# A change to a kernel

A Trainium2 kernel in raw Bass. Each change is traced through the code before it is run; then its result is given, and at the end why.

## The inputs

From the reference program:

~~~python
kernel_name = 'mk_flamingo_gated_d1_seqx_r4_ce8df3'
~~~

The reference program's inputs, by name, type and shape:

~~~text
x: float32 [4, 512, 512]
ctx_1024: float32 [4, 512, 256]
g_xattn: float32 [1]
g_ffn: float32 [1]
L0_xattn_in_proj_w: float32 [512, 256]
L0_xattn_conv_w: float32 [512, 4]
L0_xattn_conv_b: float32 [512]
L0_xattn_x_proj_w: float32 [48, 512]
L0_xattn_dt_proj_w: float32 [512, 16]
L0_xattn_dt_proj_b: float32 [512]
L0_xattn_A_log: float32 [512, 16]
L0_xattn_D: float32 [512]
L0_ffn_gate_w: float32 [16, 512]
L0_ffn_w13: float32 [16, 704, 512]
L0_ffn_w2: float32 [16, 512, 352]
L0_ffn_sw13: float32 [1408, 512]
L0_ffn_sw2: float32 [512, 704]
~~~

## The kernel

This version passes the check below. Parts that the changes do not touch are left out, as marked.

~~~python
from contextlib import ExitStack
import concourse.bass as bass
from concourse import mybir
F32 = mybir.dt.float32
F32R = mybir.dt.float32r
I32 = mybir.dt.int32
U32 = mybir.dt.uint32
ALU = mybir.AluOpType
ACT = mybir.ActivationFunctionType
AX = mybir.AxisListType
P = 128
NB, L, H = 4, 512, 512
DM, DI, DS, DR, DC = 256, 512, 16, 16, 4
J = DI // P
TC = L // P
KC = DM // P
E, TOPK, I = 16, 6, 352
NX = E + 2
HK = H // P
IP = 384
IK = IP // P
WCOLS = HK * 2 * I + IK * H
W2AT = HK * 2 * I
ROW = H + NX + 2
TOKENS = NB * L
TT = TOKENS // P
NS = 2 * TT
ROUTED = TOPK * TT + E
TILES = NS + ROUTED
NT = TILES + 8
NR = E * TT + 16
TC1 = (NB - 1) * TC
SHARE = WCOLS // 2
PEELED = NS - 1
AHEAD = 5
EARLY = 4
DTP, BP, CP, XP = 0, 32, 64, 80
# ... lines 38 to 65 stand in the diff
    late = 2 if kind in ("xlt", "gate") else 1 if kind == "szt" else 0
    return at % 2, (q + late) * USES[at % 2] + at // 2
def batch_steps(work, b):
    first, last = isinstance(b, int) and b < 1, isinstance(b, int) and b >= NB - 1
    scanned = not isinstance(b, int) or 0 <= b < NB
    out = []
    for n in range(DS):
# ... lines 73 to 79 stand in the diff
            elif scanned or (whose == "both" and not (isinstance(b, int) and b < 0)):
                out.append((kind, b, i))
            else:
                out.append(("skip", b, (kind, i)))
    return out
def stage_a(eng, work, handlers, between=None):
    def run(b):
        for kind, q, i in batch_steps(work, b):
            if kind in handlers:
                handlers[kind](q, i)
    run(-1)
    if between:
        between()
    for b in range(NB):
        run(b)
def mamba_moe(nc, x, ctxT, g_x, g_f, inT, convw, convb, xpT, dtwT, dtb, alog, dvec,
              gateT, wall, ident_d, iota_d, tri_d, ones_d, reset_d, steps_d, tile_d, ids_d, trash_d, out):
    rows_d = nc.dram_tensor("token_rows", (TOKENS + P, ROW), F32, kind="Internal").ap()
    acc_d = nc.dram_tensor("sums", (TOKENS + P, H), F32, kind="Internal").ap()
    list_d = nc.dram_tensor("token_lists", (P * NR, 1), I32, kind="Internal").ap()
# ... lines 100 to 102 left out
    rows_v = rows_d[0:TOKENS, :].rearrange("(b c p) h -> b p c h", p=P, c=TC)
    with ExitStack() as ctx:
        def alloc(stack, name, shape, dt=F32):
            return stack.enter_context(nc.sbuf_tensor(name, shape, dt))
        def sem(name):
            return ctx.enter_context(nc.semaphore(name))
        banks = [ctx.enter_context(nc.psum_tensor(f"bank{i}", [P, 512], F32)) for i in range(8)]
        ysum, dbu, misc = banks[0:4], banks[4:6], banks[6:8]
        ident = alloc(ctx, "ident", [P, P])
        sel = alloc(ctx, "sel", [P, E, TT])
        ids = alloc(ctx, "ids", [P, NS], I32)
# ... lines 114 to 116 left out
        reset = alloc(ctx, "reset", [P, E, TT])
        steps = alloc(ctx, "steps", [P, TT])
        tileno = alloc(ctx, "tileno", [P, 2, NT])
        iotab = alloc(ctx, "iotab", [P, E])
        xt = alloc(ctx, "xt", [P, 4, ROW])
        choice = alloc(ctx, "choice", [P, TT, TOPK])
        mem = ExitStack()
        delta0 = alloc(mem, "delta0", [P, J, L])
        duT0 = alloc(mem, "duT0", [P, TC, DI])
# ... lines 126 to 132 stand in the diff
        xd = alloc(mem, "xd", [XP, L])
        dtw = alloc(mem, "dtw", [DR, DI])
        dskm = alloc(mem, "dskm", [P, J, P])
        gt = alloc(mem, "gt", [P, 2, TC, DI])
        dA = alloc(mem, "dA", [P, 8, L])
        crow = alloc(mem, "crow", [P, 4, L])
        delta1 = alloc(mem, "delta1", [P, J, L])
        duT1 = alloc(mem, "duT1", [P, TC, DI])
        u1 = alloc(mem, "u1", [P, J, L])
        hs = alloc(mem, "hs", [P, 4, L])
        hc = alloc(mem, "hc", [P, 4, L])
        xlT = alloc(mem, "xlT", [P, TC, HK, P])
        szT = alloc(mem, "szT", [P, TC, H])
        delta, duT, u = (delta0, delta1), (duT0, duT1), (u0, u1)
# ... lines 147 to 160 left out
        zero = alloc(mem, "zero", [P, ROW])
        xrow = alloc(mem, "xrow", [P, 2, TC, H])
        sz = xt[:, :, 0:L]
# ... lines 164 to 169 left out
        nmr2 = alloc(mem, "nmr2", [P, TC])
        du = alloc(mem, "du", [P, J, L])
        y = du
        btn = alloc(mem, "btn", [P, TC, DS])
        btc = alloc(mem, "btc", [P, TC, DS])
# ... lines 175 to 181 stand in the diff
        sm = alloc(mem, "sm", [P, TC])
        rsm = alloc(mem, "rsm", [P, TC])
# ... lines 184 to 192 stand in the diff
        mem.close()
        wraw = alloc(ctx, "wraw", [P, WCOLS])
        w = alloc(ctx, "w", [P, 4 * WCOLS], F32R)
        sg = alloc(ctx, "sg", [P, 2, I])
        am = alloc(ctx, "am", [P, 2, IP])
        ys = alloc(ctx, "ys", [P, 4, H])
        cc = alloc(ctx, "cc", [P, 2])
        slot = alloc(ctx, "slot", [P, NT])
        xh = alloc(ctx, "xh", [P, 2, H], F32R)
        xl = alloc(ctx, "xl", [P, 2, H], F32R)
        ah = alloc(ctx, "ah", [P, 2, IP], F32R)
        al = alloc(ctx, "al", [P, 2, IP], F32R)
        upto = alloc(ctx, "upto", [P, E, TC1])
        rank = alloc(ctx, "rank", [P, E, TC1])
        ranki = alloc(ctx, "ranki", [P, E, TC1], I32)
        lowi = alloc(ctx, "lowi", [P, E, TC1], I32)
        highi = alloc(ctx, "highi", [P, E, TC1], I32)
        place = alloc(ctx, "place", [P, E, TC1])
# ... lines 211 to 235 left out
        full = [sem("misc_full0"), sem("misc_full1")]
# ... lines 237 to 250 left out
        raised = sem("raised")
# ... lines 252 to 254 left out
        st_done = sem("st_done")
        delta_done = sem("delta_done")
# ... lines 257 to 266 left out
        dskm_done = sem("dskm_done")
        x2_done = sem("x2_done")
        xadd_done = sem("xadd_done")
        bag2_done = sem("bag2_done")
        rstd2_done = sem("rstd2_done")
# ... lines 272 to 277 stand in the diff
        wh_done = sem("wh_done")
        wl_done = sem("wl_done")
        loaded = [sem(f"loaded{i}") for i in range(4)]
        gathered = [sem(f"gathered{i}") for i in range(4)]
# ... lines 282 to 288 stand in the diff
        counts_read = sem("counts_read")
        pos_ready = sem("pos_ready")
        epi_full = sem("epi_full")
        epi_gone = sem("epi_gone")
        listed = sem("listed")
# ... lines 294 to 311 left out
        GATE_STEPS = 15
        N_CONST = 13
        N_PLAN = 7
        def at_least(eng, s, v):
            if isinstance(v, int) and v <= 0:
                return
            eng.wait_ge(s, v)
        waited = {e: sem(f"waited_{e}") for e in ("sp", "act", "dve", "pe", "pool")}
        def apart(eng, s, v, who):
            at_least(eng, s, v)
            if not isinstance(v, int):
                eng.sem_inc(waited[who], 1)
        def through(t, s):
            return 16 * (t // 4 + 1) if isinstance(t, int) else 4 * t + 16 - 4 * s
        def rows_in(eng, t, s, m, who):
            if isinstance(t, int) and t < NS:
                eng.wait_ge(loaded[s], 16 * (t // 4 + 1))
# ... lines 329 to 338 left out
        def _(sp):
# ... lines 340 to 345 left out
            with nc.allow_non_contiguous_dma(reason="per-channel vectors of 512 values"):
                for dst, src in consts:
                    sp.dma_start(dst[:], src).then_inc(const_in, 16)
                sp.wait_ge(zero_done, 1)
                sp.dma_start(rows_d[TOKENS:TOKENS + P, :], zero[:]).then_inc(rows_stored, 16)
                sp.dma_start(acc_d[TOKENS:TOKENS + P, :], zero[:, 0:H]).then_inc(base_stored, 16)
                sp.dma_start(list_d.rearrange("(p t) a -> p (t a)", p=P), trash_d).then_inc(blank_in, 16)
            def load(q, _):
# ... lines 354 to 356 left out
                sp.dma_start(ctxt[:], ctxT[bass.ds(q, 1)].rearrange("a (k p) t -> p (a k) t", p=P)).then_inc(ctx_in, 16)
            def xrow_(q, _):
# ... lines 359 to 361 left out
                sp.dma_start(xrow[:, bass.ds(q % 2, 1)].rearrange("p a c h -> p (a c) h"),
                             x_rows[bass.ds(q, 1)].rearrange("a p c h -> p (a c) h")).then_inc(xrow_in, 16)
            def xproj(q, _):
                bank, m = use("xproj", 0, q)
                apart(sp, gone[bank], m + 1, "sp")
                sp.dma_start(c_d[bass.ds(q, 1)].rearrange("a n t -> (a n) t"), xd[CP:CP + DS, :]).then_inc(cd_stored, 16)
            def c_row(b, n):
                if n == 0:
                    apart(sp, cd_stored, 16 * (b + 1), "sp")
                apart(sp, hc_done, (b * DS + n - 3) * J, "sp")
                src = c_d[bass.ds(b, 1), n, :].rearrange("a t -> (a t)")
                sp.dma_start(crow[:, n % 4, :], src.partition_broadcast(P)).then_inc(crow_in[n % 4], 16)
            def step(b, n):
                if n + 3 < DS:
                    c_row(b, n + 3)
                elif b < NB - 1:
                    c_row(b + 1, n + 3 - DS)
                if b == NB - 1 and n == 2:
                    sp.wait_ge(dA_done, b * DS * J)
                    sp.wait_ge(g_done, b * DS)
                    sp.wait_ge(summed, (b - 1) * DS * J + J)
                    fetch(0)
                if b == NB - 1 and n == DS - 1:
                    bank, m = use("szt", 3, b)
                    sp.wait_ge(full[bank], m + 1)
                    for t in range(4):
                        x_load(t)
                    fetch(1)
# ... lines 390 to 399 stand in the diff
                for dst, src in ((ids[:], ids_d), (tri[:], tri_d), (ones[:], ones_d),
                                 (reset[:], reset_d), (steps[:], steps_d), (tileno[:], tile_d), (iotab[:], iota_d)):
                    sp.dma_start(dst, src).then_inc(plan_in, 16)
            def fetch(e):
# ... lines 404 to 422 stand in the diff
            with sp.Fori(3, NX) as e:
                fetch(e)
            sp.wait_ge(meta_ready, 2)
            tiles = tiles_but_12(sp) + 12
            for s in range(4):
                apart(sp, added[s], 4 * tiles, "sp")
            sp.dma_start(out.rearrange("b s h -> (b s) h"), acc_d[0:TOKENS, :]).then_inc(copied, 16)
            sp.wait_ge(copied, 16)
        @block.scalar
        def _(act):
# ... lines 433 to 437 left out
            def evacuate(stage, i, q, dst, cols, parts=P):
                bank, m = use(stage, i, q)
                apart(act, full[bank], m + 1, "act")
                nc.scalar.copy(dst, misc[bank][0:parts, 0:cols]).then_inc(gone[bank], 1)
            def rstd_(b, _):
                own = not (isinstance(b, int) and b == NB)
# ... lines 444 to 456 left out
            def inproj(q, j):
                bank, m = use("inproj", j, q)
                act.wait_ge(full[bank], m + 1)
                if j == 0:
                    at_least(act, summed, (q - 2) * DS * J + J)
                nc.scalar.activation(u[q % 2][:, j, :], misc[bank][:], ACT.Copy, scale=cw[:, j, 3:4]).then_inc(tap_done, 1)
# ... lines 463 to 468 left out
            def siluz(b, _):
                apart(act, nmr_done, b + 1, "act")
                if b > 0:
                    bank, m = use("szt", 3, b - 1)
                    act.wait_ge(full[bank], m + 1)
# ... lines 474 to 476 left out
            def xproj(q, _):
                at_least(act, cd_stored, 16 * q)
                if not (isinstance(q, int) and q == 0):
                    bank, m = use("bt", 0, q - 1)
                    act.wait_ge(full[bank], m + 1)
                evacuate("xproj", 0, q, xd[:], L, XP)
            def bt(q, _):
                evacuate("bt", 0, q, btn[:].rearrange("p c n -> p (c n)"), TC * DS)
            def decay(q, j):
# ... lines 486 to 489 left out
                nc.scalar.activation(du[:, j, :], misc[bank][:], ACT.Abs, bias=dtbias[:, j:j + 1]).then_inc(gone[bank], 1)
                act.wait_ge(gone[bank], m + 1)
                nc.scalar.activation(du[:, j, :], du[:, j, :], ACT.Exp, scale=-1.0).then_inc(se_done, 1)
            def softplus(q, _):
                at_least(act, delta_done, J * q)
                for j in range(J):
                    act.wait_ge(se_done, J * q + j + 1)
                    nc.scalar.activation(sw[:, j, :], du[:, j, :], ACT.Ln, bias=one[:]).then_inc(sw_done, 1)
            def norm(b, _):
                act.wait_ge(nmr2_done, b + 1)
                act.wait_ge(rows_stored, 16 * (b + 1))
                for t in range(TC):
                    nc.scalar.activation(rowb[:, t, 0:H], xrow[:, b % 2, t, :], ACT.Identity, bias=nmr2[:, t:t + 1],
                                         scale=rstd2[:, t:t + 1]).then_inc(norm_done, 1)
            def dut(q, j):
                bank, m = use("dut", j, q)
                apart(act, full[bank], m + 1, "act")
                nc.scalar.copy(duT[q % 2][:, :, j * P:(j + 1) * P],
                               misc[bank][:].rearrange("p (c t) -> p c t", t=P)).then_inc(gone[bank], 1)
            def szt(b, t):
                bank, m = use("szt", t, b)
                act.wait_ge(full[bank], m + 1)
                at_least(act, y_done, TC * (b - 1) + t + 1)
                nc.scalar.activation(szT[:, t, :], misc[bank][:], ACT.Copy, scale=tgx[:, 0:1]).then_inc(gone[bank], 1)
                act.sem_inc(szt_done, 1)
            def step(b, n):
# ... lines 516 to 533 left out
                if b == NB - 1 and n == 7:
                    act.wait_ge(delta_done, J * NB)
                    act.wait_ge(summed, (b - 1) * DS * J + J)
                    split_high(0, 0)
            def xlt(b, t):
                evacuate("xlt", t, b, xlT[:, t, :, :].rearrange("p k m -> p (k m)"), H)
            def gate(b, _):
                bank, m = use("gate", 0, b)
                act.wait_ge(gone[bank], m + 1)
                nc.scalar.activation(ex[:], lgs[:], ACT.Exp).then_inc(exp_done, 1)
# ... lines 544 to 617 left out
        def _(pool):
            def step(b, n):
                pool.wait_ge(crow_in[n % 4], 16 * (b * (DS // 4) + n // 4 + 1))
                for j in range(J):
                    i = (b * DS + n) * J + j
                    pool.wait_ge(scanned, i + 1)
                    at_least(pool, summed, i - 3)
                    nc.gpsimd.tensor_tensor(hc[:, j, :], hs[:, j, :], crow[:, n % 4, :], ALU.mult).then_inc(hc_done, 1)
                if b == NB - 1 and n >= 8:
                    if n == 8:
                        pool.wait_ge(wh_done, 2)
                        pool.wait_ge(delta_done, J * NB)
# ... lines 630 to 632 left out
            def low_piece(e, k, pieces):
                size, base = WCOLS // pieces, (e % 2) * 2 * WCOLS
                at = k * size
                low = nc.gpsimd.tensor_tensor(w[:, base + WCOLS + at:base + WCOLS + at + size], wraw[:, at:at + size],
                                              w[:, base + at:base + at + size], ALU.subtract)
                if k == pieces - 1:
                    low.then_inc(wl_done, 1)
            def x2_(b, t):
                pool.wait_ge(y_done, TC * b + t + 1)
                nc.gpsimd.tensor_tensor(xrow[:, b % 2, t, :], y[:, t, :], xrow[:, b % 2, t, :], ALU.add).then_inc(xadd_done, 1)
# ... lines 643 to 648 stand in the diff
                apart(pool, wh_done, 2 * (e + 1), "pool")
                nc.gpsimd.tensor_tensor(columns(w, at + WCOLS, WCOLS), wraw[:], columns(w, at, WCOLS), ALU.subtract).then_inc(wl_done, 1)
            def gather(t, s):
                apart(pool, xt_turned, t - 3, "pool")
                apart(pool, cc_done, t - 3, "pool")
                apart(pool, gid_done, t + 1, "pool")
                pool.indirect_dma_start(xt[:, s, :], None, rows_d[:, :],
                                        bass.IndirectOffsetOnAxis(ap=gid[:, s:s + 1], axis=0)).then_inc(gathered[s], 16)
# ... lines 657 to 659 left out
            def add(t, s):
                apart(pool, ys_done, t + 1, "pool")
                which = ids[:, t:t + 1] if isinstance(t, int) and t < NS else aid[:, s:s + 1]
                if not (isinstance(t, int) and t < NS):
                    apart(pool, aid_done, t + 1, "pool")
                pool.indirect_dma_start(acc_d[:, :], bass.IndirectOffsetOnAxis(ap=which, axis=0), ys[:, s, :], None,
                                        compute_op=ALU.add).then_inc(added[s], 16)
            def list_tokens(i):
# ... lines 668 to 671 left out
                if i == TC1 * TOPK // 4:
                    pool.wait_ge(pos_ready, 2)
                for c in range(4 * i, 4 * i + 4):
                    chunk = c % TC1 if c < TC1 * TOPK else TC1 + (c - TC1 * TOPK) % TC
                    pool.indirect_dma_start(list_d[:, :], bass.IndirectOffsetOnAxis(ap=posi[:, c:c + 1], axis=0),
                                            ids[:, chunk:chunk + 1], None).then_inc(listed, 16)
            def next_weights(t):
                e = pool.value_load(meta[0:1, 2, bass.ds(t, 1)], min_val=0, max_val=NX - 1)
                with pool.If(e > 0):
                    split_low(e)
            def expert_starts(t, k):
                first = pool.value_load(meta[0:1, 3, bass.ds(t, 1)], min_val=0, max_val=1)
                with pool.If(first > 0):
                    all_added(t, k)
            for t in range(TC):
                x2_(NB - 1, t)
# ... lines 688 to 693 stand in the diff
                    split_low(2)
                    all_added(t, 0)
                if t == TC1:
                    pool.wait_ge(base_stored, 16 * (NB + 1))
                add(t, t % 4)
# ... lines 699 to 702 left out
                if t + 1 < TT * TOPK // 4:
                    list_tokens(t + 1)
                elif t + 1 == TT * TOPK // 4:
                    pool.wait_ge(listed, 16 * TOPK * TT)
# ... lines 707 to 709 left out
            with pool.Fori(0, groups - 2) as i:
                for k in range(4):
                    t = 4 * i + NS + k
                    gather(t + AHEAD, (k + AHEAD) % 4)
                    next_weights(t)
                    expert_starts(t, k)
                    add(t, k)
            rest = tiles_but_12(pool) + 4
            for k in range(8):
                if k + AHEAD < 8:
                    gather(rest + k + AHEAD, (k + AHEAD) % 4)
                next_weights(rest + k)
                expert_starts(rest + k, k % 4)
                add(rest + k, k % 4)
        @block.vector
        def _(dve):
            nc.vector.memset(eps[:], LN_EPS)
            nc.vector.memset(one[:], 1.0).then_inc(setup_dve, 1)
# ... lines 728 to 733 stand in the diff
            dve.wait_ge(setup_dve, 3)
            nc.vector.tensor_scalar(rowb[:, :, H:H + 2], rowb[:, :, H:H + 2], tgf[:, 0:1], None,
                                    ALU.mult).then_inc(setup_dve, 1)
            def stats(q, _):
                apart(dve, xrow_in, 16 * (q + 1), "dve")
                if not (isinstance(q, int) and q == 0):
                    apart(dve, siluz_done, J * q, "dve")
                for c in range(TC):
                    nc.vector.bn_stats(bst[:, c, :], xrow[:, bass.ds(q % 2, 1), c, :].rearrange("p a h -> p (a h)")).then_inc(bst_done, 1)
# ... lines 743 to 746 left out
            def nmr_(b, _):
                if b > 0:
                    dve.wait_ge(rstd2_done, b)
                    at_least(dve, norm_done, TC * (b - 1))
                    nc.vector.scalar_tensor_tensor(out=nmr2[:], in0=bag2[:, :, 0], scalar=-1.0, in1=rstd2[:],
                                                   op0=ALU.mult, op1=ALU.mult).then_inc(nmr2_done, 1)
                if b < NB:
                    dve.wait_ge(rstd_done, b + 1)
                    nc.vector.scalar_tensor_tensor(out=nmr[:], in0=bag[:, :, 0], scalar=-1.0, in1=rstd[:],
                                                   op0=ALU.mult, op1=ALU.mult).then_inc(nmr_done, 1)
            def inproj(q, j):
                bank, m = use("inproj", j, q)
                dve.wait_ge(tap_done, J * q + j + 1)
                uj = u[q % 2][:, j, :]
                for k in (2, 1, 0):
                    late = 3 - k
                    if late > 1:
                        dve.wait_ge(conv_done, 2 * (J * q + j) + late - 1)
                    nc.vector.scalar_tensor_tensor(out=uj[:, late:L], in0=misc[bank][:, 0:L - late], scalar=cw[:, j, k:k + 1],
                                                   in1=uj[:, late:L], op0=ALU.mult, op1=ALU.add).then_inc(conv_done if k else gone[bank], 1)
            def row(a, q, j):
                return a[:, bass.ds(q % 2, 1), j, :].rearrange("p a t -> p (a t)")
            def dt(q, j):
                bank, m = use("dt", j, q)
                if j == 0:
                    if not (isinstance(q, int) and q < 2):
                        apart(dve, dA_done, (q - 1) * DS * J, "dve")
                dve.wait_ge(full[bank], m + 1)
                nc.vector.tensor_scalar(delta[q % 2][:, j, :], misc[bank][:], dtbias[:, j:j + 1], 0.0, ALU.add, ALU.max).then_inc(floor_done, 1)
            def delta_(q, j):
# ... lines 777 to 787 stand in the diff
            def step(b, n):
                for j in range(J):
                    i = (b * DS + n) * J + j
                    dve.wait_ge(dA_done, i + 1)
                    dve.wait_ge(turned, i + 1)
                    at_least(dve, hc_done, i - 3)
                    nc.vector.tensor_tensor_scan(hs[:, j, :], dA[:, 4 * (n % 2) + j, :], dbu[j % 2][:], 0.0,
                                                 ALU.mult, ALU.add).then_inc(scanned, 1)
            def y_(b, _):
                if b == NB - 1:
                    bank, m = use("szt", 3, b)
                else:
                    bank, m = use("dut", 3, b + 1)
                dve.wait_ge(full[bank], m + 1)
                bank, m = use("szt", 3, b)
                dve.wait_ge(gone[bank], m + 1)
                dve.wait_ge(summed, (b + 1) * DS * J)
                for t in range(TC):
                    nc.vector.tensor_tensor(y[:, t, :], ysum[t][:], szT[:, t, :], ALU.mult).then_inc(y_done, 1)
            def x2_(b, t):
                dve.wait_ge(xadd_done, TC * b + t + 1)
                nc.vector.bn_stats(bst2[:, t, :], row(xrow, b, t)).then_inc(x2_done, 1)
# ... lines 810 to 814 left out
            def gate(b, part):
                last = b == NB - 1
                done = [(0, 1, 7)[part]]
                steps = GATE_STEPS * b
                def chained(ins):
                    ins.then_inc(gate_step, 1)
                    done[0] += 1
                    apart(dve, gate_step, steps + done[0], "dve")
                if part == 0:
                    bank, m = use("gate", 0, b)
                    at = banks[6] if last else misc[bank]
                    logits = at[:, 0:TC * E].rearrange("p (c e) -> p c e", e=E)
                    if last:
                        dve.wait_ge(epi_full, TC + 1)
                    else:
                        dve.wait_ge(full[bank], m + 1)
                    chained(nc.vector.tensor_reduce(mx[:], logits, AX.X, ALU.max))
                    nc.vector.tensor_tensor(lgs[:], logits, mx[:].unsqueeze(2).to_broadcast([P, TC, E]),
                                            ALU.subtract).then_inc(epi_gone if last else gone[bank], 1)
                    return
                if part == 2:
                    gate_late(b, chained)
                    assert done[0] == GATE_STEPS
                    return
                dve.wait_ge(exp_done, b + 1)
                chained(nc.vector.tensor_reduce(sm[:], ex[:], AX.X, ALU.add))
                chained(nc.vector.reciprocal(rsm[:], sm[:]))
                chained(nc.vector.tensor_tensor(sc[:], ex[:], rsm[:].unsqueeze(2).to_broadcast([P, TC, E]), ALU.mult))
                for t in range(TC):
                    ins = nc.vector.max(m8[:, t, :], sc[:, t, :])
                chained(ins)
# ... lines 846 to 866 stand in the diff
            def chained(ins):
                ins.then_inc(plan_step, 1)
                steps_done[0] += 1
                dve.wait_ge(plan_step, steps_done[0])
            def rank_tokens(part):
                chunks, at = (TC1, TC)[part], (0, TC1)[part]
                before = banks[6][:, 0:E * chunks].rearrange("p (e c) -> p e c", c=chunks)
                total = banks[6][:, E * TC1:E * (TC1 + chunks)].rearrange("p (e c) -> p e c", c=chunks)
                sums, ranks = upto[:, :, 0:chunks], rank[:, :, 0:chunks]
# ... lines 876 to 879 left out
                for e in range(E):
                    ins = nc.vector.tensor_tensor_scan(upto[:, e, 0:chunks], reset[:, e, 0:chunks], rank[:, e, 0:chunks], 0.0, ALU.mult, ALU.add)
                chained(ins)
                chained(nc.vector.tensor_tensor(ranks, sums, ranks, ALU.subtract))
                if part == 1:
                    chained(nc.vector.tensor_tensor(ranks, ranks, count_e[:].unsqueeze(2).to_broadcast([P, E, chunks]), ALU.add))
                nc.vector.tensor_tensor(ranki[:, :, 0:chunks], ranks, before, ALU.add).then_inc(counts_read, 1)
# ... lines 887 to 892 left out
            def place_tokens(part):
                chunks = (TC1, TC)[part]
# ... lines 895 to 899 left out
            def match_choices(part):
                chunks, at = (TC1, TC)[part], (0, TC1)[part]
# ... lines 902 to 905 left out
            def place_choices(part):
                chunks, at = (TC1, TC)[part], (0, TC1)[part]
                chained(nc.vector.tensor_reduce(posf[:, 0:chunks], eqb[:, 0:chunks], AX.X, ALU.add))
                nc.vector.tensor_copy(posi[:, at * TOPK:(at + chunks) * TOPK].rearrange("p (k c) -> p c k", c=chunks),
                                      posf[:, 0:chunks]).then_inc(pos_ready, 1)
# ... lines 911 to 931 left out
            def fill_table():
# ... lines 933 to 942 left out
                nc.vector.scalar_tensor_tensor(out=meta[:, 2, :], in0=slot[:], scalar=1.0, in1=fresh[:],
                                               op0=ALU.add, op1=ALU.mult).then_inc(meta_ready, 1)
            def x_low(t, s):
                dve.wait_ge(xh_done, t + 1)
                at_least(dve, up_done, t - 1)
                nc.vector.tensor_tensor(xl[:, s, :], banks[4][:], xh[:, s, :], ALU.subtract).then_inc(xl_done, 1)
            def take_weight(t, s4, m=None):
# ... lines 950 to 955 left out
                nc.vector.tensor_copy(cc[:, s4 % 2:s4 % 2 + 1], xt[:, s4, H - 1 + e:H + e] if isinstance(e, int) else xt[:, s4, bass.ds(H - 1 + e, 1)]).then_inc(cc_done, 1)
            def ids_column(t):
                return dve.value_load(meta[0:1, 4, bass.ds(t, 1)], min_val=0, max_val=NR - 1)
            def gather_ids(t, s4):
                nc.vector.tensor_copy(gid[:, s4:s4 + 1], lists[:, bass.ds(ids_column(t), 1)]).then_inc(gid_done, 1)
            def add_ids(t, s4):
                apart(dve, added[s4], through(t - 4, s4), "dve")
                nc.vector.tensor_copy(aid[:, s4:s4 + 1], lists[:, bass.ds(ids_column(t), 1)]).then_inc(aid_done, 1)
            def multiply(t, s):
# ... lines 965 to 967 left out
                nc.vector.scalar_tensor_tensor(out=am[:, s, 0:I], in0=sg[:, s, :], scalar=cc[:, s:s + 1],
                                               in1=banks[1 + 2 * s][:, 0:I], op0=ALU.mult, op1=ALU.mult).then_inc(am_done, 1)
            def a_low(t, s):
                dve.wait_ge(ah_done, t + 1)
                at_least(dve, down_done, t - 1)
                nc.vector.tensor_tensor(al[:, s, :], banks[5][:, 0:IP], ah[:, s, :], ALU.subtract).then_inc(al_done, 1)
# ... lines 974 to 1005 left out
            for t in range(1, PEELED):
                if t + AHEAD == NS:
                    dve.wait_ge(ids_in, 16)
                    dve.sem_inc(gid_done, NS)
                    dve.sem_inc(aid_done, NS)
# ... lines 1011 to 1050 left out
        def _(pe):
            pe.wait_ge(const_in, 16 * N_CONST)
            def claim(stage, i, q, held=False):
                bank, m = use(stage, i, q)
                if held:
                    apart(pe, gone[bank], m, "pe")
                else:
                    at_least(pe, gone[bank], m)
                return misc[bank], full[bank]
            def inproj(q, j):
                pe.wait_ge(ctx_in, 16 * (q + 1))
                bank, done = claim("inproj", j, q)
                for k in range(KC):
                    mm = nc.tensor.matmul(bank[:], inw[:, k, j * P:(j + 1) * P], ctxt[:, k, :], start=k == 0, stop=k == KC - 1)
                mm.then_inc(done, 1)
            def xproj(q, _):
                pe.wait_ge(silu_done, J * (q + 1))
                bank, done = claim("xproj", 0, q)
                for k in range(J):
                    mm = nc.tensor.matmul(bank[0:XP, :], xpw[:, k, :], u[q % 2][:, k, :],
                                          start=k == 0, stop=k == J - 1)
                mm.then_inc(done, 1)
            def dt(q, j):
# ... lines 1074 to 1076 left out
                bank, done = claim("dt", j, q)
                nc.tensor.matmul(bank[:], dtw[:, j * P:(j + 1) * P], xd[DTP:DTP + DR, :], start=True, stop=True).then_inc(done, 1)
            def bt(q, _):
                bank, done = claim("bt", 0, q, True)
                if not (isinstance(q, int) and q == 0):
                    apart(pe, btc_done, q, "pe")
                for t in range(TC):
                    mm = nc.tensor.transpose(bank[:, t * DS:(t + 1) * DS], xd[BP:BP + DS, t * P:(t + 1) * P], ident[BP:BP + DS, BP:BP + DS])
                mm.then_inc(done, 1)
            def dut(q, j):
                pe.wait_ge(du_done, J * q + j + 1)
                bank, done = claim("dut", j, q)
                for t in range(TC):
                    mm = nc.tensor.transpose(bank[:, t * P:(t + 1) * P], du[:, j, t * P:(t + 1) * P], ident[:])
                mm.then_inc(done, 1)
            def add_product(b, n, j):
# ... lines 1093 to 1100 left out
                for t in range(TC):
                    mm = nc.tensor.matmul(ysum[t][:, cols], hc[:, j, t * P:(t + 1) * P], ident[:], start=False, stop=n == DS - 1,
                                          is_transpose=True, skip_group_check=True)
                mm.then_inc(summed, 1)
            def step(b, n):
                before = (b, n - 1) if n else None if isinstance(b, int) and b == 0 else (b - 1, DS - 1)
                pe.wait_ge(g_done, b * DS + n + 1)
                for j in range(J):
                    at_least(pe, scanned, (b * DS + n) * J + j - 1)
                    for t in range(TC):
                        mm = nc.tensor.transpose(dbu[j % 2][:, t * P:(t + 1) * P], gt[:, n % 2, t, j * P:(j + 1) * P], ident[:])
                    mm.then_inc(turned, 1)
                    if before:
                        add_product(*before, j)
            def skip(q, which):
                kind, i = which
                bank, m = use(kind, i, q)
                at_least(pe, gone[bank], m)
                pe.sem_inc(full[bank], 1)
                pe.sem_inc(gone[bank], 1)
            def szt(b, t):
                pe.wait_ge(siluz_done, J * (b + 1))
                bank, done = claim("szt", t, b)
                for j in range(J):
                    mm = nc.tensor.transpose(bank[:, j * P:(j + 1) * P], sz[:, j, t * P:(t + 1) * P], ident[:])
                mm.then_inc(done, 1)
            def xlt(b, t):
                pe.wait_ge(norm_done, TC * b + t + 1)
                bank, done = claim("xlt", t, b)
                for k in range(HK):
                    mm = nc.tensor.transpose(bank[:, k * P:(k + 1) * P], rowb[:, t, k * P:(k + 1) * P], ident[:])
                mm.then_inc(done, 1)
# ... lines 1133 to 1146 stand in the diff
                    pe.wait_ge(gone[0], (NB + 1) * USES[0])
# ... lines 1148 to 1154 stand in the diff
                pe.wait_ge(norm_done, TC * (NB - 1) + t + 1)
                if t == 0:
                    pe.wait_ge(counts_read, 1)
                else:
                    pe.wait_ge(epi_gone, t)
                for k in range(HK):
                    mm = nc.tensor.transpose(banks[6][:, k * P:(k + 1) * P], rowb[:, t, k * P:(k + 1) * P], ident[:])
                mm.then_inc(epi_full, 1)
            def last_gate():
                pe.wait_ge(epi_gone, TC)
                for t in range(TC):
                    for k in range(HK):
                        mm = nc.tensor.matmul(banks[6][:, t * E:(t + 1) * E], xlT[:, t, k, :], gw[:, k, :],
                                              start=k == 0, stop=k == HK - 1)
                mm.then_inc(epi_full, 1)
            def turn_x(t, s, m=None):
# ... lines 1171 to 1174 left out
                for k in range(HK):
                    mm = nc.tensor.transpose(banks[4][:, k * P:(k + 1) * P], xt[:, s, k * P:(k + 1) * P], ident[:])
                mm.then_inc(xt_turned, 1)
            def up(t, s, chunks, off):
# ... lines 1179 to 1182 left out
                for k in chunks:
                    high, low = xh[:, s, k * P:(k + 1) * P], xl[:, s, k * P:(k + 1) * P]
                    for n, (xx, ww) in enumerate(((high, 0), (high, WCOLS), (low, 0))):
                        first, last = k == 0 and n == 0, k == HK - 1 and n == 2
                        nc.tensor.matmul(gate_bank[:, 0:I], xx, columns(w, off + ww + k * 2 * I, I), start=first, stop=last)
                        mm = nc.tensor.matmul(up_bank[:, 0:I], xx, columns(w, off + ww + k * 2 * I + I, I), start=first, stop=last)
                if chunks[-1] == HK - 1:
                    mm.then_inc(up_done, 1)
            def turn_a(t, s):
                pe.wait_ge(am_done, t + 1)
                at_least(pe, al_done, t)
                for k in range(IK):
                    mm = nc.tensor.transpose(banks[5][:, k * P:(k + 1) * P], am[:, s, k * P:(k + 1) * P], ident[:])
                mm.then_inc(am_turned, 1)
            def down(t, s, off):
# ... lines 1198 to 1201 left out
                for k in range(IK):
                    high, low = ah[:, s, k * P:(k + 1) * P], al[:, s, k * P:(k + 1) * P]
                    for n, (aa, ww) in enumerate(((high, 0), (high, WCOLS), (low, 0))):
                        mm = nc.tensor.matmul(banks[7][:], aa, columns(w, off + ww + W2AT + k * H, H),
                                              start=k == 0 and n == 0, stop=k == IK - 1 and n == 2)
                mm.then_inc(down_done, 1)
# ... lines 1208 to 1295 left out
~~~

## The check

Each version is built for the chip and then run in the instruction-level simulator with its race detector on. The run must end, and the outputs must be finite and agree with the reference within bounds. A version can fail by a data race, a semaphore race, a deadlock, NaN or inf, wrong values, a read of memory that it has not written, or a refusal by the build. The simulator fills memory that was never written with NaN and refuses most reads of bytes that still belong to an earlier tile.

## Change 1, to the kernel above

~~~diff
--- before.py
+++ after.py
@@ -38,28 +38,28 @@
 LN_EPS = 1e-5
 PE_WORK = {0: [("inproj", "pre", 0), ("inproj", "pre", 1)], 2: [("inproj", "pre", 2)], 4: [("inproj", "pre", 3)],
            6: [("xlt", "epi", 0), ("xlt", "epi", 1)], 7: [("xlt", "epi", 2), ("xlt", "epi", 3)],
-           8: [("xproj", "pre", 0), ("gate", "epi", 0)], 9: [("dt", "pre", 0), ("dt", "pre", 1)],
-           10: [("dt", "pre", 2), ("dt", "pre", 3)], 11: [("bt", "pre", 0), ("szt", "own", 0)],
-           12: [("szt", "own", 1), ("szt", "own", 2)], 13: [("szt", "own", 3), ("dut", "pre", 0)],
+           8: [("xproj", "pre", 0)], 9: [("dt", "pre", 0), ("dt", "pre", 1)],
+           10: [("dt", "pre", 2), ("dt", "pre", 3), ("gate", "epi", 0)], 11: [("gate2", "epi", 0), ("bt", "pre", 0)],
+           12: [("szt", "own", 0), ("szt", "own", 1)], 13: [("szt", "own", 2), ("szt", "own", 3), ("dut", "pre", 0)],
            14: [("dut", "pre", 1), ("dut", "pre", 2)], 15: [("dut", "pre", 3)]}
 ACT_WORK = {1: [("inproj", "pre", 0), ("inproj", "pre", 1)], 3: [("inproj", "pre", 2)], 4: [("rstd", "both", 0)],
             5: [("inproj", "pre", 3), ("norm", "epi", 0)], 6: [("silu", "pre", 0), ("siluz", "own", 0)],
             7: [("xlt", "epi", 0), ("xlt", "epi", 1)], 8: [("xlt", "epi", 2), ("xlt", "epi", 3)],
-            9: [("xproj", "pre", 0), ("gate", "epi", 0)], 10: [("decay", "pre", 0), ("decay", "pre", 1)],
+            9: [("xproj", "pre", 0)], 10: [("decay", "pre", 0), ("decay", "pre", 1)],
             11: [("decay", "pre", 2), ("decay", "pre", 3), ("softplus", "pre", 0)],
-            12: [("bt", "pre", 0), ("szt", "own", 0)], 13: [("szt", "own", 1), ("szt", "own", 2)],
-            14: [("szt", "own", 3), ("dut", "pre", 0)], 15: [("dut", "pre", 1), ("dut", "pre", 2), ("dut", "pre", 3)]}
+            12: [("bt", "pre", 0)], 13: [("szt", "own", 0), ("gate", "epi", 0), ("szt", "own", 1)],
+            14: [("szt", "own", 2), ("szt", "own", 3), ("dut", "pre", 0)], 15: [("dut", "pre", 1), ("dut", "pre", 2), ("dut", "pre", 3)]}
 DVE_WORK = {0: [("y", "epi", 0)], 1: [("inproj", "pre", 0)], 2: [("x2", "epi", 0), ("x2", "epi", 1), ("inproj", "pre", 1)],
             3: [("x2", "epi", 2), ("x2", "epi", 3), ("stats2", "epi", 0)], 4: [("inproj", "pre", 2), ("nmr", "both", 0)],
-            5: [("inproj", "pre", 3)], 9: [("gate", "epi", 0), ("dt", "pre", 0), ("dt", "pre", 1)],
-            10: [("dt", "pre", 2), ("dt", "pre", 3), ("gate", "epi", 1)], 11: [("gate", "epi", 2)],
-            12: [("delta", "pre", 0)], 13: [("delta", "pre", 1), ("delta", "pre", 2)], 14: [("delta", "pre", 3)],
-            15: [("stats", "pre", 0)]}
+            5: [("inproj", "pre", 3)], 6: [("gate", "late", 1)], 7: [("gate", "late", 2)],
+            9: [("dt", "pre", 0), ("dt", "pre", 1)], 10: [("dt", "pre", 2), ("dt", "pre", 3)],
+            11: [("gate", "epi", 0), ("stats", "pre", 0)], 12: [("delta", "pre", 0)],
+            13: [("delta", "pre", 1), ("delta", "pre", 2), ("gate", "end", 1)], 14: [("delta", "pre", 3), ("gate", "end", 2)]}
 POOL_WORK = {1: [("x2", "epi", 0), ("x2", "epi", 1)], 2: [("x2", "epi", 2), ("x2", "epi", 3)],
              11: [("delta", "pre", 0), ("delta", "pre", 1)], 12: [("delta", "pre", 2), ("delta", "pre", 3)]}
-SP_WORK = {0: [("load", "pre", 0)], 3: [("x2", "epi", 0)], 8: [("xrow", "pre", 0)], 10: [("xproj", "pre", 0)],
-           13: [("gate", "epi", 0)]}
-BANK_USES = [(kind, i) for n in sorted(PE_WORK) for kind, whose, i in PE_WORK[n]]
+SP_WORK = {0: [("load", "pre", 0)], 3: [("x2", "epi", 0)], 6: [("rows", "epi", 0), ("xrow", "pre", 0)], 9: [("weights", "late", 0)],
+           10: [("xproj", "pre", 0)], 15: [("weights", "end", 0)]}
+BANK_USES = [(kind, i) for n in sorted(PE_WORK) for kind, whose, i in PE_WORK[n] if kind != "gate2"]
 USES = tuple(len(BANK_USES[k::2]) for k in range(2))
 def use(kind, i, q):
     at = BANK_USES.index((kind, i))
@@ -73,7 +73,15 @@
         if scanned:
             out.append(("step", b, n))
         for kind, whose, i in work.get(n, ()):
-            if whose == "pre":
+            if whose == "late":
+                if b >= 2:
+                    out.append((kind, b - 2, i))
+            elif whose == "end":
+                if b == NB - 1:
+                    out.append((kind, b - 1, i))
+            elif kind == "gate2" and first:
+                continue
+            elif whose == "pre":
                 out.append(("skip" if last else kind, b + 1, (kind, i) if last else i))
             elif whose == "epi":
                 out.append(("skip" if first else kind, b - 1, (kind, i) if first else i))
@@ -126,7 +134,7 @@
         u0 = alloc(mem, "u0", [P, J, L])
         sw = alloc(mem, "sw", [P, J, L])
         st1 = alloc(mem, "st1", [P, L])
-        st2 = alloc(mem, "st2", [P, L])
+        spare = alloc(mem, "spare", [P, L])
         ctxt = alloc(mem, "ctxt", [P, KC, L])
         inw = alloc(mem, "inw", [P, KC, DI])
         xpw = alloc(mem, "xpw", [P, J, XP])
@@ -175,7 +183,8 @@
         bst2 = alloc(mem, "bst2", [P, TC, 6])
         bag2 = alloc(mem, "bag2", [P, TC, 2])
         rstd2 = alloc(mem, "rstd2", [P, TC])
-        rowb = alloc(mem, "rowb", [P, TC, ROW])
+        rowb = alloc(mem, "rowb", [P, TC, H + 2])
+        wts = alloc(mem, "wts", [P, TC, ROW - H - 2])
         mx = alloc(mem, "mx", [P, TC])
         lgs = alloc(mem, "lgs", [P, TC, E])
         ex = alloc(mem, "ex", [P, TC, E])
@@ -184,9 +193,7 @@
         sc = alloc(mem, "sc", [P, TC, E])
         m8 = alloc(mem, "m8", [P, TC, 8])
         ix = alloc(mem, "ix", [P, TC, 8], U32)
-        ixf = alloc(mem, "ixf", [P, TC, 8])
         eq = alloc(mem, "eq", [P, TC, E, TOPK])
-        mask = alloc(mem, "mask", [P, TC, E])
         s6 = alloc(mem, "s6", [P, TC])
         r6 = alloc(mem, "r6", [P, TC])
         r6g = alloc(mem, "r6g", [P, TC])
@@ -272,6 +279,7 @@
         norm_done = sem("norm_done")
         base_stored = sem("base_stored")
         rows_stored = sem("rows_stored")
+        wts_stored = sem("wts_stored")
         gate_step = sem("gate_step")
         exp_done = sem("exp_done")
         raw_in = sem("raw_in")
@@ -282,7 +290,6 @@
         zero_done = sem("zero_done")
         blank_in = sem("blank_in")
         plan_in = sem("plan_in")
-        sel_done = sem("sel_done")
         counted = sem("counted")
         plan_step = sem("plan_step")
         meta_ready = sem("meta_ready")
@@ -390,10 +397,12 @@
             def x2(b, _):
                 apart(sp, xadd_done, TC * (b + 1), "sp")
                 sp.dma_start(acc_v[bass.ds(b, 1)].rearrange("a p c h -> p (a c) h"), xrow[:, bass.ds(b % 2, 1)].rearrange("p a c h -> p (a c) h")).then_inc(base_stored, 16)
-            def gate(b, _):
-                apart(sp, gate_step, GATE_STEPS * (b + 1), "sp")
-                apart(sp, norm_done, TC * (b + 1), "sp")
-                sp.dma_start(rows_v[bass.ds(b, 1)].rearrange("a p c h -> p (a c) h"), rowb[:]).then_inc(rows_stored, 16)
+            def rows(b, _):
+                sp.wait_ge(norm_done, TC * (b + 1))
+                sp.dma_start(rows_v[b, :, :, 0:H + 2], rowb[:]).then_inc(rows_stored, 16)
+            def weights(b, _):
+                sp.wait_ge(gate_step, GATE_STEPS * (b + 1))
+                sp.dma_start(rows_v[b, :, :, H + 2:ROW], wts[:]).then_inc(wts_stored, 16)
             def first_rows():
                 for n in range(3):
                     c_row(0, n)
@@ -404,19 +413,20 @@
                 at_least(sp, wl_done, e)
                 sp.dma_start(wraw[:], wall[bass.ds(e, 1)].rearrange("a p c -> p (a c)")).then_inc(raw_in, 16)
             def x_load(t):
-                sp.wait_ge(rows_stored, 16 * (NB if t % TT < TC1 else NB + 1))
+                sp.wait_ge(rows_stored, 16 * (t % TT // TC + 2))
                 if t >= 4:
                     sp.wait_ge(xt_turned, t - 3)
                     sp.wait_ge(cc_done, t - 3)
                 at = P * (t % TT)
                 sp.dma_start(xt[:, t % 4, :], rows_d[at:at + P, :]).then_inc(loaded[t % 4], 16)
-            stage_a(sp, SP_WORK, {"load": load, "xrow": xrow_, "xproj": xproj, "step": step, "x2": x2, "gate": gate}, first_rows)
+            stage_a(sp, SP_WORK, {"load": load, "xrow": xrow_, "xproj": xproj, "step": step, "x2": x2, "rows": rows, "weights": weights}, first_rows)
             x2(NB - 1, 0)
             for t in range(4, 10):
                 x_load(t)
-            gate(NB - 1, 0)
+            rows(NB - 1, 0)
             for t in range(10, 20):
                 x_load(t)
+            weights(NB - 1, 0)
             fetch(2)
             for t in range(20, NS):
                 x_load(t)
@@ -643,6 +653,8 @@
             def delta_(q, j):
                 pool.wait_ge(sw_done, J * q + j + 1)
                 nc.gpsimd.tensor_tensor(sw[:, j, :], sw[:, j, :], delta[q % 2][:, j, :], ALU.add).then_inc(raised, 1)
+                pool.wait_ge(raised, 2 * (J * q + j) + 1)
+                nc.gpsimd.tensor_tensor(sw[:, j, :], sw[:, j, :], du[:, j, :], ALU.add).then_inc(raised, 1)
             stage_a(pool, POOL_WORK, {"step": step, "x2": x2_, "delta": delta_})
             def split_low(e):
                 at = (e % 2) * 2 * WCOLS
@@ -688,6 +700,8 @@
             list_tokens(0)
             pool.wait_ge(base_stored, 16 * NB)
             for t in range(NS):
+                if t + AHEAD == NS:
+                    pool.wait_ge(wts_stored, 16 * NB)
                 if t + AHEAD >= NS:
                     gather(t + AHEAD, (t + AHEAD) % 4)
                 if t == TT:
@@ -728,6 +742,7 @@
             dve.wait_ge(setup_act, 3)
             nc.vector.tensor_scalar(aneg[:], aneg[:], -1.0, None, ALU.mult).then_inc(setup_dve, 1)
             nc.vector.memset(zero[:], 0.0).then_inc(zero_done, 1)
+            nc.vector.memset(wts[:], 0.0)
             nc.vector.memset(rowb[:], 1.0).then_inc(setup_dve, 1)
             for j in range(J):
                 nc.vector.tensor_scalar(dskm[:, j, :], ident[:], dsk[:, j:j + 1], None, ALU.mult).then_inc(dskm_done, 1)
@@ -777,11 +792,9 @@
                 i = J * q + j
                 dve.wait_ge(se_done, i + 1)
                 nc.vector.tensor_scalar(st1[:], du[:, j, :], 1.0, -1.0, ALU.add, ALU.add).then_inc(st_done, 1)
-                dve.wait_ge(st_done, 2 * i + 1)
-                nc.vector.tensor_tensor(st2[:], du[:, j, :], st1[:], ALU.subtract).then_inc(st_done, 1)
-                dve.wait_ge(st_done, 2 * i + 2)
-                dve.wait_ge(raised, i + 1)
-                nc.vector.tensor_tensor(delta[q % 2][:, j, :], sw[:, j, :], st2[:], ALU.add).then_inc(delta_done, 1)
+                dve.wait_ge(st_done, i + 1)
+                dve.wait_ge(raised, 2 * (i + 1))
+                nc.vector.tensor_tensor(delta[q % 2][:, j, :], sw[:, j, :], st1[:], ALU.subtract).then_inc(delta_done, 1)
                 dve.wait_ge(delta_done, i + 1)
                 dve.wait_ge(silu_done, i + 1)
                 nc.vector.tensor_tensor(du[:, j, :], delta[q % 2][:, j, :], u[q % 2][:, j, :], ALU.mult).then_inc(du_done, 1)
@@ -846,21 +859,21 @@
                 for t in range(TC):
                     ins = nc.vector.max_index(ix[:, t, :], m8[:, t, :], sc[:, t, :])
                 chained(ins)
-                chained(nc.vector.tensor_copy(ixf[:], ix[:]))
+                chained(nc.vector.tensor_copy(choice[:, b * TC:(b + 1) * TC, :], ix[:, :, 0:TOPK]))
                 assert done[0] == 7
             def gate_late(b, chained):
+                chosen = sel[:, :, b * TC:(b + 1) * TC].rearrange("p e c -> p c e")
                 chained(nc.vector.tensor_tensor(
                     eq[:], iota16[:].unsqueeze(1).unsqueeze(3).to_broadcast([P, TC, E, TOPK]),
-                    ixf[:, :, 0:TOPK].unsqueeze(2).to_broadcast([P, TC, E, TOPK]), ALU.is_equal))
-                chained(nc.vector.tensor_reduce(mask[:], eq[:], AX.X, ALU.add))
-                nc.vector.tensor_copy(sel[:, :, bass.ds(b * TC, TC)].rearrange("p e c -> p c e"), mask[:]).then_inc(sel_done, 1)
-                nc.vector.tensor_copy(choice[:, bass.ds(b * TC, TC), :], ixf[:, :, 0:TOPK]).then_inc(sel_done, 1)
-                chained(nc.vector.tensor_tensor(sc[:], mask[:], sc[:], ALU.mult))
+                    choice[:, b * TC:(b + 1) * TC, :].unsqueeze(2).to_broadcast([P, TC, E, TOPK]), ALU.is_equal))
+                chained(nc.vector.tensor_reduce(chosen, eq[:], AX.X, ALU.add))
+                chained(nc.vector.tensor_tensor(sc[:], chosen, sc[:], ALU.mult))
                 chained(nc.vector.tensor_reduce(s6[:], m8[:, :, 0:TOPK], AX.X, ALU.add))
                 chained(nc.vector.tensor_scalar(s6[:], s6[:], 1e-20, None, ALU.add))
                 chained(nc.vector.reciprocal(r6[:], s6[:]))
                 chained(nc.vector.tensor_scalar(r6g[:], r6[:], tgf[:, 0:1], None, ALU.mult))
-                chained(nc.vector.tensor_tensor(rowb[:, :, H + 2:H + NX], sc[:], r6g[:].unsqueeze(2).to_broadcast([P, TC, E]), ALU.mult))
+                at_least(dve, wts_stored, 16 * b)
+                chained(nc.vector.tensor_tensor(wts[:, :, 0:E], sc[:], r6g[:].unsqueeze(2).to_broadcast([P, TC, E]), ALU.mult))
             stage_a(dve, DVE_WORK, {"stats": stats, "inproj": inproj, "dt": dt, "delta": delta_, "step": step, "y": y_,
                                     "x2": x2_, "nmr": nmr_, "stats2": stats2, "gate": gate})
             steps_done, plan_done = [0], [0]
@@ -1133,14 +1146,19 @@
             def gate(b, _):
                 xb, xm = use("xlt", 3, b)
                 pe.wait_ge(gone[xb], xm + 1)
-                bank, done = claim("gate", 0, b)
-                for t in range(TC):
+                bank, _ = claim("gate", 0, b)
+                gate_tiles(bank, 0)
+            def gate2(b, _):
+                bank, m = use("gate", 0, b)
+                gate_tiles(misc[bank], TC // 2).then_inc(full[bank], 1)
+            def gate_tiles(bank, first):
+                for t in range(first, first + TC // 2):
                     for k in range(HK):
                         mm = nc.tensor.matmul(bank[:, t * E:(t + 1) * E], xlT[:, t, k, :], gw[:, k, :],
                                               start=k == 0, stop=k == HK - 1)
-                mm.then_inc(done, 1)
+                return mm
             stage_a(pe, PE_WORK, {"inproj": inproj, "xproj": xproj, "bt": bt, "dt": dt, "dut": dut, "step": step,
-                                 "szt": szt, "xlt": xlt, "gate": gate, "skip": skip})
+                                 "szt": szt, "xlt": xlt, "gate": gate, "gate2": gate2, "skip": skip})
             def count(part):
                 chunks, at = (TC1, TC)[part], (0, TC1)[part]
                 if part == 0:
@@ -1148,7 +1166,7 @@
                     pe.wait_ge(plan_in, 16 * N_PLAN)
                 else:
                     pe.wait_ge(epi_gone, TC + 1)
-                pe.wait_ge(sel_done, 2 * (at + chunks) // TC)
+                pe.wait_ge(gate_step, GATE_STEPS * ((at + chunks) // TC))
                 nc.tensor.matmul(banks[6][:, 0:E * chunks], tri[:], sel[:, :, at:at + chunks], start=True, stop=True)
                 nc.tensor.matmul(banks[6][:, E * TC1:E * (TC1 + chunks)], ones[:], sel[:, :, at:at + chunks], start=True, stop=True).then_inc(counted, 1)
             def last_xlt(t):
~~~

### Trace

1. The hunks, in the diff's order.
 - Work tables: PE `gate` moves to 10 with `gate2` at 11. ACT `gate` moves to 13. DVE gate parts move to 11, 6/7 (`late`) and 13/14 (`end`), and DVE `stats` to 11. SP gets `rows`, `weights` and an earlier `xrow`.
 - `BANK_USES` skips `gate2`, and `batch_steps` gets `late`, `end` and the `gate2` skip.
 - `st2` becomes `spare`. `rowb` shrinks to H+2 columns, and `wts` holds 18.
 - `ixf`, `mask` and `sel_done` go; `wts_stored` arrives.
 - The SP gate store splits in two. `x_load` waits on `16 * (t % TT // TC + 2)`. `weights(NB - 1, 0)` comes after `x_load(19)`.
 - Pool adds `du` into `sw`, and DVE subtracts `st1`.
 - `gate` part 1 writes `choice`; `gate_late` writes `sel` and `wts`. `count` waits on `gate_step`.

2. Banks. The new order is inproj 0-3, xlt 4-7, xproj 8, dt 9-12, gate 13, bt 14, szt 15-18, dut 19-22. That is 23 uses, so `USES` is (12, 11) as before. Bank 1 takes inproj1, inproj3, xlt1, xlt3, dt0, dt2, gate (6), szt0 (7). PE claims gate at `gone[1]` of 6, counted within the round, and writes tiles 0-1. `gate2` writes tiles 2-3 and increments `full`. Between them PE uses only dbu and ysum. The next bank 1 claim, szt0, needs 7, which DVE's `lgs` gives. No second use enters the bank.

3. Could PE hang at slot 10? Gate needs dt2 gone, which ACT gives in slot 11. dA holds two steps, so ACT step 11 needs scans of step 9, which are done. ACT's exact waits in lines 516-533 are left out. DVE dt2 and dt3 follow step 10, whose `turned` PE has given. Pool's step 10, j=3, needs `summed` of 40, and PE step 10 gives that with the product of step 9. In slot 12, szt1 needs bt gone, which is ACT slot 12. In slot 13, szt3 needs szt1 gone, after ACT's gate exp, which needs only DVE slot 11. The printed waits form no cycle.

4. Gate parts by run. Run 1: part 0 of q=0 at slot 11, exp at ACT 13. Run 2: parts 1 and 2 of q=0 at slots 6 and 7, then part 0 of q=1. Run 3: parts 1 and 2 of q=1, part 0 of q=2 at 11, exp at 13, parts 1 and 2 of q=2 at 13 and 14. The steps are 1, then 2-7, then 8-15, so `GATE_STEPS` of 15 holds and so does the assert. `lgs` and `ex` are each reused only after `exp_done` or the DVE part that read them. ACT's gate wait of 7 on `gone[1]` comes after its own szt0 raised it to 8. The PE claim of 7 orders DVE's increment before that.

5. New operands. `choice` is F32 [P,16,6], and the copy from U32 takes six columns. `eq` compares [P,4,16,6], and the reduce writes the permuted `sel` view [P,4,16]. All are SBUF operands starting at partition 0. `count(0)` waits for 45 and `count(1)` for 60; each covers its reduce at step 9 of the batch. `gate_late(3)` waits for `wts_stored` of 48, given by the stores of q=0 (run 2), q=1 (run 3 slot 9) and q=2 (run 3 slot 15). No cycle comes from it.

6. `wts` columns 16 and 17 are zeroed by the memset, before the `rowb` memset whose increment DVE waits on. The `wts` overwrite for b waits `16 * b`, so the store before it has been read out. `rowb` is rewritten only after `rows_stored` of `16 * (b + 1)`, and the rows store waits `norm_done`.

7. Softplus. Pool waits `sw_done`, raises once, waits 2i+1, then adds `du`. DVE waits 2(i+1) before reading `sw`, and writes `du` only after `delta_done`. `st1` is rewritten after the same wait. The result is ln + relu + du - st1, whose rounding stays near one ulp of the largest term. Nothing breaks.

8. `stats` at 11 waits `xrow_in` and `siluz_done` of J*q, which ACT gives at slot 6 of the same run. The waits of `xrow_` (359-361) are left out, so its WAR cannot be judged in print.

9. DRAM rows. `x_load(t)` still reads `rows_d[at:at + P, :]`, all 532 columns, but waits only `rows_stored`, which now covers columns 0-513. Columns 514-531 come from `weights`, counted on `wts_stored`, and SP never waits on that semaphore. Does something else order them?
 - Tiles 0-3 (batch 0): DVE `gate_late(1)` in run 3 waits `wts_stored` 16, and SP's `weights(1)` then waits gate_step 30. Ordered before slot 15.
 - Tiles 4-7 (batch 1): `gate_late(2)` waits 32, and SP's `weights(2)` waits gate_step 45 before these loads. Ordered.
 - Tiles 8-11 (batch 2): `weights(2)` is issued at run 3 slot 15. `x_load(8)` waits `rows_stored` 64, `xt_turned` 5 and `cc_done` 5. The only DVE wait for 48 is in `gate_late(3)`. Its place in the tail (974-1050) is left out; if it stands before `take_weight(4)`, `cc_done` carries the order.

10. Where could it stand? The old code held `x_load(10)` until gate_step 60, so gate(3) had only to finish by tile 9. The new SP code moves `weights(3)` far behind, past load 19. PE's `last_xlt`, `last_gate` and DVE's three parts must all run first. An order before tile 4 is possible but no printed line gives it. The Trainium skill's page DMA: Bandwidth & Descriptors says that two DMAs on one queue are not ordered and that a dependent read needs the earlier DMA's semaphore. The write of columns 514-531 of rows 1024-1151 and the read by `x_load(8)` are then unordered.

11. Tiles 12-15 (batch 3): the loads wait `rows_stored` 80, which `rows(3)` gives. `weights(3)` is issued only after `x_load(19)`, so columns 514-531 of those rows are unwritten when read. The values go unused, since shared tiles take columns H and H+1, but the transfer reads never-written DRAM. Is the later store racing these loads? `x_load(19)` waits `xt_turned` 16, so tiles 0-15 have landed. That WAR closes.

12. The gathers need the weights. Pool waits `wts_stored` 64 at `t + AHEAD == NS`, before its first gather. Closed.

13. Weighing. Banks, gate steps and softplus hold. The weak place is the full-row `x_load` after the store was split. For batch 2 it most likely overlaps the in-flight `weights(2)` with no wait, and it is met first. For batch 3 it reads unwritten columns on every schedule, a little later, if the simulator objects to copying them. The forecast is a DRAM data race between `weights(2)` and `x_load(8)`, with the unwritten read as the second candidate.

Verdict before the run: it fails with a data race (chance of passing: 36 in 100).

### Result

The version produced NaN or inf.

~~~text
NonfiniteError: token_rows has 2304 nan elements, 3.3834586466165413%
~~~

## Trying a fix

Step 11 found it: 2304 is 128 x 18, one tile's columns 514-531, and 3.38% is 18/532. `x_load(12)` most likely reads them before `weights(NB - 1, 0)`. Loading only H + 2 columns cures this; shared tiles need no routed weights.

~~~diff
--- before.py
+++ after.py
@@ -419,5 +419,5 @@
                     sp.wait_ge(cc_done, t - 3)
                 at = P * (t % TT)
-                sp.dma_start(xt[:, t % 4, :], rows_d[at:at + P, :]).then_inc(loaded[t % 4], 16)
+                sp.dma_start(xt[:, t % 4, 0:H + 2], rows_d[at:at + P, 0:H + 2]).then_inc(loaded[t % 4], 16)
             stage_a(sp, SP_WORK, {"load": load, "xrow": xrow_, "xproj": xproj, "step": step, "x2": x2, "rows": rows, "weights": weights}, first_rows)
             x2(NB - 1, 0)
~~~

The loads now read exactly the columns that `rows_stored` covers, so neither the unwritten weights nor `weights(2)` in flight can touch them. The full-row gathers stay behind `wts_stored` of 64. No semaphore count or allocation changes. The remaining risk is a left-out reader of `xt` beyond column 513 for a shared tile, or a race that the NaN hid. Both seem unlikely. Chance of passing: 82 in 100.

The patched version passed the check.

The pass confirms that full-row loads brought the NaN in; it does not show which tile was reported, and the patched version was not run on a chip. The patch cures the fault and adds no wait. It gives up only copying 18 columns that shared tiles leave unused. Waiting on `wts_stored` in `x_load`, with `weights(NB - 1, 0)` issued before load 12, is another place, at the cost of added order; it was not run. That no left-out line reads those columns was a guess.

## Why change 1 failed

The rule that decides is in the check's text: never-written memory is filled with NaN, and a version fails by NaN, here already when a copy moves it. By itself a store's semaphore vouches for the bytes of the stores that raise it and never for those of a store issued later; such bytes need an order through another wait. Before the change one store wrote whole rows, so `rows_stored` covered every column that `x_load` copied.

On a chip only the checker's objection seems to remain: the transpose reads columns below H, and shared weights sit in `H:H + 2`, so the stale columns look unused (not run).

The trace in hindsight. Step 11 found the cause, but step 13 ranked it below the possible overlap of `weights(2)` with `x_load(8)` and hedged it with "if the simulator objects to copying them". The check's printed text settles that. The assumption left unchecked was that the batch 2 pair is unordered.

Step 10 went too far in calling the batch 2 pair unordered. The failing run reported no race there. The patched version has no such pair, because its loads no longer touch those columns. Steps 11 and 13 also missed the second pass over the rows: `x_load(28)` to `x_load(31)` read batch 3's full rows after `weights(3)` is issued. The patch removes that pair too.

The counts of step 2 (banks), step 4 (15 gate steps) and step 11 (`xt_turned` 16 at `x_load(19)`) recount correctly.

To carry over. When one store of a DRAM row is split into two with separate semaphores, check every reader's column range against the stores that its waits cover, directly or through another engine's waits. Rank a copy that certainly precedes the second store, even of unused columns, above an overlap that is only possible.
